# Start-up and tail scheduling of the expert pipeline: early table reads, a longer and later PE warm-up, reordered last pair

A Trainium2 kernel in raw Bass, reviewed for correctness before it was run.

## The reference

~~~python
import numpy as np
import jax
import jax.numpy as jnp
def _softmax(x, axis=-1):
    return jax.nn.softmax(x, axis=axis)
def _gelu(x):
    return jax.nn.gelu(x, approximate=True)
def _silu(x):
    return jax.nn.silu(x)
def _sigmoid(x):
    return jax.nn.sigmoid(x)
def _layernorm(x, axis=-1, eps=1e-05):
    m = jnp.mean(x, axis=axis, keepdims=True)
    v = jnp.var(x, axis=axis, keepdims=True)
    return (x - m) / jnp.sqrt(v + eps)
def _scatter_add(tgt, idx, src, axis=0):
    return tgt.at[idx].add(src)
def _segment_sum(src, seg, n):
    return jax.ops.segment_sum(src, seg, n)
kernel_name = 'mk_adaln_ffn_d1_seqx_r4_25146e'
def setup_inputs(seed: int=0):
    np.random.seed(seed)
    _w = jnp.asarray
    def _rec_inputs():
        import jax
        import jax.numpy as jnp
        _rk = jax.random.key(seed)
        x = -0.0003929 + 0.9999 * jax.random.normal(jax.random.fold_in(_rk, 1), (2, 1024, 256), jnp.float32)
        _lenS = 1024 - jax.random.randint(jax.random.fold_in(_rk, 7), (2,), 0, max(1, 1024 // 4) + 1, jnp.int32)
        _lenS2 = 1024 - jax.random.randint(jax.random.fold_in(_rk, 8), (2,), 0, max(1, 1024 // 4) + 1, jnp.int32)
        fside_Bx1x1024x16_0 = 0.00222621 + 0.99962 * jax.random.normal(jax.random.fold_in(_rk, 11), (2, 1, 256, 16), jnp.float32)
        cond_1024 = -0.00745576 + 0.997402 * jax.random.normal(jax.random.fold_in(_rk, 12), (2, 256), jnp.float32)
        return (x, fside_Bx1x1024x16_0, cond_1024)
    x, fside_Bx1x1024x16_0, cond_1024 = _rec_inputs()
    def _L0_cond_setup():
        import jax, jax.numpy as jnp
        import numpy as np
        B, F_, IN, OUT, R = (32, 128, 256, 256, 16)
        key = jax.random.key(seed)
        ks = jax.random.split(key, 6)
        x = jax.random.normal(ks[0], (B, F_, IN), dtype=jnp.float32)
        u = jax.random.normal(ks[1], (B, 1, OUT, R), dtype=jnp.float32)
        v = jax.random.normal(ks[2], (B, 1, IN, R), dtype=jnp.float32)
        b = jax.random.normal(ks[3], (B, 1, OUT), dtype=jnp.float32)
        lim = 1.0 / np.sqrt(IN)
        W = jax.random.uniform(ks[4], (OUT, IN), minval=-lim, maxval=lim, dtype=jnp.float32)
        fc_bias = jax.random.uniform(ks[5], (OUT,), minval=-lim, maxval=lim, dtype=jnp.float32)
        return {'x': x, 'u': u, 'v': v, 'b': b, 'W': W, 'fc_bias': fc_bias}
    _L0_cond_all = _L0_cond_setup()
    _L0_cond_in = {k: v for k, v in _L0_cond_all.items() if k in ('W', 'fc_bias')}
    del _L0_cond_all
    def _L0_ffn_setup():
        import jax, jax.numpy as jnp
        import numpy as np
        B, S, H = (4, 512, 256)
        E, K, INTER = (16, 2, 128)
        ALPHA, LIMIT = (1.702, 7.0)
        key = jax.random.key(seed)
        ks = jax.random.split(key, 6)
        return {'hidden_states': jax.random.normal(ks[0], (B, S, H), jnp.float32), 'router_weight': jax.random.normal(ks[1], (H, E), jnp.float32) * 0.02, 'gate_up_proj': jax.random.normal(ks[2], (E, H, 2 * INTER), jnp.float32) * 0.02, 'gate_up_proj_bias': jax.random.normal(ks[3], (E, 2 * INTER), jnp.float32) * 0.02, 'down_proj': jax.random.normal(ks[4], (E, INTER, H), jnp.float32) * 0.02, 'down_proj_bias': jax.random.normal(ks[5], (E, H), jnp.float32) * 0.02}
    _L0_ffn_all = _L0_ffn_setup()
    _L0_ffn_in = {k: v for k, v in _L0_ffn_all.items() if k in ('router_weight', 'gate_up_proj', 'gate_up_proj_bias', 'down_proj', 'down_proj_bias')}
    del _L0_ffn_all
    return {'x': x, 'fside_Bx1x1024x16_0': fside_Bx1x1024x16_0, 'cond_1024': cond_1024, 'L0_cond_W': _L0_cond_in['W'], 'L0_cond_fc_bias': _L0_cond_in['fc_bias'], 'L0_ffn_router_weight': _L0_ffn_in['router_weight'], 'L0_ffn_gate_up_proj': _L0_ffn_in['gate_up_proj'], 'L0_ffn_gate_up_proj_bias': _L0_ffn_in['gate_up_proj_bias'], 'L0_ffn_down_proj': _L0_ffn_in['down_proj'], 'L0_ffn_down_proj_bias': _L0_ffn_in['down_proj_bias']}
def reference(x, fside_Bx1x1024x16_0, cond_1024, L0_cond_W, L0_cond_fc_bias, L0_ffn_router_weight, L0_ffn_gate_up_proj, L0_ffn_gate_up_proj_bias, L0_ffn_down_proj, L0_ffn_down_proj_bias):
    import jax
    import jax.numpy as jnp
    def _L0_cond_ref(x, u, v, b, W, fc_bias):
        import jax, jax.numpy as jnp
        import numpy as np
        B, F_, IN, OUT, R = (32, 128, 256, 256, 16)
        inch = x.shape[-1]
        r = v.shape[-1]
        z1 = jnp.einsum('bfi,bir->bfr', x, v[:, 0]) / inch
        z = jnp.einsum('bfr,bor->bfo', z1, u[:, 0]) / r
        y = jnp.einsum('bfi,oi->bfo', x, W) + fc_bias + z + b
        return jax.nn.gelu(y, approximate=False)
    def _L0_ffn_ref(hidden_states, router_weight, gate_up_proj, gate_up_proj_bias, down_proj, down_proj_bias):
        import jax, jax.numpy as jnp
        import numpy as np
        B, S, H = (4, 512, 256)
        E, K, INTER = (16, 2, 128)
        ALPHA, LIMIT = (1.702, 7.0)
        b, s, h = hidden_states.shape
        x = hidden_states.reshape(-1, h)
        logits = x @ router_weight
        topk_w, topk_i = jax.lax.top_k(logits, K)
        topk_w = jax.nn.softmax(topk_w, axis=-1)
        one_hot = (topk_i[..., None] == jnp.arange(E)[None, None, :]).astype(topk_w.dtype)
        scores = jnp.einsum('tk,tke->te', topk_w, one_hot)
        gu = jnp.einsum('th,ehf->tef', x, gate_up_proj) + gate_up_proj_bias
        gate = gu[..., ::2]
        up = gu[..., 1::2]
        gate = jnp.minimum(gate, LIMIT)
        up = jnp.clip(up, -LIMIT, LIMIT)
        glu = gate * jax.nn.sigmoid(gate * ALPHA)
        act = (up + 1.0) * glu
        out = jnp.einsum('tei,eih,te->th', act, down_proj, scores)
        out = out + jnp.einsum('te,eh->th', scores, down_proj_bias)
        return out.reshape(b, s, h)
    x = x + _L0_ffn_ref(_L0_cond_ref(x, fside_Bx1x1024x16_0, fside_Bx1x1024x16_0, cond_1024[:, None, :], L0_cond_W, L0_cond_fc_bias), L0_ffn_router_weight, L0_ffn_gate_up_proj, L0_ffn_gate_up_proj_bias, L0_ffn_down_proj, L0_ffn_down_proj_bias)
    return x
_drawn_inputs = setup_inputs
def setup_inputs(seed=0):
    import zlib
    import numpy as np
    out = dict(_drawn_inputs(seed))
    spreads = {}
    factors = {'fside_Bx1x1024x16_0': 8.0,
     'L0_cond_W': 2.9,
     'L0_cond_fc_bias': 8.0,
     'L0_ffn_gate_up_proj_bias': 23.601,
     'L0_ffn_down_proj_bias': 4.153}
    for name, (base, spread) in spreads.items():
        noise = np.random.default_rng([zlib.crc32(name.encode()), seed]).standard_normal(out[name].shape)
        drawn = base * np.exp(spread * noise) if base else spread * noise
        out[name] = jnp.asarray(drawn.astype(out[name].dtype))
    for name, factor in factors.items():
        out[name] = (out[name] * factor).astype(out[name].dtype)
    return out
~~~

## The kernel before

This version passed the check below.

Parts that the change does not touch are left out, as marked.

~~~python
import concourse.bass as bass
from concourse import mybir
from contextlib import ExitStack
FP32 = mybir.dt.float32
FP32R = mybir.dt.float32r
BF16 = mybir.dt.bfloat16
U32 = mybir.dt.uint32
I32 = mybir.dt.int32
ALU = mybir.AluOpType
ACT = mybir.ActivationFunctionType
AX = mybir.AxisListType
ALPHA, LIMIT = 1.702, 7.0
SIG_MAX = 0.9999933036
def adaln_moe_ffn(nc, x, fside, cond, cond_w, fc_bias, router_w, gate_up, gate_up_bias, down, down_bias, out):
    P = 128
    B, S, H = x.shape
    R = fside.shape[3]
    E, _, F2 = gate_up.shape
    INTER = F2 // 2
    TOPK = 2
    T = B * S
    NT = T // P
    HC = H // P
    GT = 4
    NG = NT // GT
    GPB = NG // B
    MAX_BLOCKS = T * TOPK // P + E - 1
    PAIRS_IN_BODY = 4
    RING = 2 * PAIRS_IN_BODY
    ITERS = -(-MAX_BLOCKS // RING)
    NB = ITERS * RING
    REGION = T + P
    XROWS = E * REGION + P
    WE = 2
    WARM0, WARM1 = 14, 30
    PARTS = ("hi", "lo")
    SPLIT_AT = (0, 0, WE, 3 * WE, E)
    SPLIT_AFTER = [range(SPLIT_AT[g], SPLIT_AT[g + 1], WE) for g in range(NG)]
    RW = H + 1
    SKIP = T * TOPK
    E1 = E + 1
    x_v = x.rearrange("b (t p) h -> p (b t) h", p=P)
    out_v = out.rearrange("b (t p) h -> p (b t) h", p=P)
    xs = nc.dram_tensor("dispatched", (XROWS, RW), FP32, kind="Internal").ap()
    rs = nc.dram_tensor("pair_results", (T * TOPK, H), FP32, kind="Internal").ap()
    rs_v = rs.rearrange("(k t p) h -> p k t h", p=P, k=TOPK)
    ctx = ExitStack()
    with ctx:
        def sb(name, shape, dt=FP32):
            return ctx.enter_context(nc.sbuf_tensor(name, shape, dt))
        def sem(name):
            return ctx.enter_context(nc.semaphore(name))
        x_sb = sb("x_sb", [P, NT, H])
        fs_nat = sb("fs_nat", [P, B, HC, R])
        fcb = sb("fcb", [P, HC])
        cnd = sb("cnd", [P, B, HC])
        rw = sb("rw", [P, HC, E])
        wgu_raw = sb("wgu_raw", [P, E * HC * F2])
        wd_raw = sb("wd_raw", [P, E * H])
        wgu = {"hi": sb("wgu_hi", [P, E * HC * F2], FP32R), "lo": wgu_raw[:, :].bitcast(FP32R)}
        wd = {"hi": sb("wd_hi", [P, E * H], FP32R), "lo": wd_raw[:, :].bitcast(FP32R)}
        braw = sb("braw", [E, 2, F2])
        bsplit = {part: sb(f"bsplit_{part}", [E, 2, F2], FP32R) for part in PARTS}
        brow = sb("brow", [4, E * F2], FP32R)
        picksf = sb("picksf", [4, 2, P])
        picks = sb("picks", [4, 2, P], FP32R)
        ident = sb("ident", [P, P])
        tri = sb("tri", [P, P], BF16)
        trif = sb("trif", [E1, E1])
        ones_b = sb("ones_b", [P, P], BF16)
        ones_f = sb("ones_f", [E1, P])
        iota_e = sb("iota_e", [P, E])
        ebase = sb("ebase", [P, E])
        iota_blk = sb("iota_blk", [E1, NB])
        iota_cnt = sb("iota_cnt", [E1, NT])
        ecol = sb("ecol", [E1, 4])
        pad = sb("pad", [P, RW])
# ... lines 78 to 83 left out
        cbias = sb("cbias", [P, B, HC])
        yrow = sb("yrow", [P, NT, RW])
        lg = sb("lg", [P, NT, E])
        top = sb("top", [P, NT, 8])
        topi = sb("topi", [P, NT, 8], U32)
        mask = sb("mask", [P, GT, TOPK, E])
        multi = sb("multi", [P, GT, E1], BF16)
        gsum = sb("gsum", [P, NG, E1], BF16)
        rbase = sb("rbase", [P, GT, E])
        prod = sb("prod", [P, GT, TOPK, E])
        slot = sb("slot", [P, NT, TOPK], U32)
        ldif = sb("ldif", [P, NT])
        score = sb("score", [P, TOPK, NT])
        cnt = sb("cnt", [E1, 1])
        over = sb("over", [E1, NT])
        nblk = sb("nblk", [E1, 1])
        cexc = sb("cexc", [E1, 1])
# ... lines 101 to 106 left out
        table = sb("table", [1, 2, NB], I32)
        yg = sb("yg", [P, RING, RW])
        idx = sb("idx", [P, RING], U32)
        ygT = {part: sb(f"ygT_{part}", [P, 2, 2, HC, P], FP32R) for part in PARTS}
        sig, up1, gup, act = (room[:, n, :].rearrange("p (b j f) -> p b j f", b=2, j=2) for n in range(4))
        actT = {part: sb(f"actT_{part}", [P, 2, 2, P], FP32R) for part in PARTS}
        res = sb("res", [P, RING, H])
        xT = yg[:, :, :].rearrange("p a b -> p (a b)")[:, 0:2 * HC * GT * P].rearrange(
            "p (b c s) -> p b c s", b=2, c=HC)
        yT = res[:, :, :].rearrange("p a b -> p (a b)").rearrange("p (b c s) -> p b c s", b=2, c=HC)
        def second(t):
            return yg[:, t, 0:H] if t < RING else res[:, t - RING, :]
        bank = [ctx.enter_context(nc.psum_tensor(f"bank{i}", [P, 512], FP32)) for i in range(8)]
        s_ident0 = sem("s_ident0")
# ... lines 121 to 126 left out
        s_router_in = sem("s_router_in")
        s_x = [sem(f"s_x{g}") for g in range(NG)]
        s_w = [sem(f"s_w{n}") for n in range(E // WE)]
        s_whi = sem("s_whi")
# ... lines 131 to 137 left out
        s_eb = sem("s_eb")
        s_prefill = sem("s_prefill")
        s_fsT_ps = sem("s_fsT_ps")
        s_fsT = sem("s_fsT")
# ... lines 142 to 154 left out
        s_v = sem("s_v")
        s_first = [sem(f"s_first{g}") for g in range(NG)]
        s_second = sem("s_second")
        s_cnt = sem("s_cnt")
        s_nblk = sem("s_nblk")
        s_pre = sem("s_pre")
        s_own = sem("s_own")
        s_tab_ps = sem("s_tab_ps")
        s_table = sem("s_table")
        s_yg = [sem(f"s_yg{u}") for u in range(PAIRS_IN_BODY)]
        s_ygT_ps = sem("s_ygT_ps")
        s_yhi = sem("s_yhi")
# ... lines 167 to 174 left out
        s_res = sem("s_res")
        s_stored = [sem(f"s_stored{u}") for u in range(PAIRS_IN_BODY)]
        s_idx = sem("s_idx")
        s_dv = sem("s_dv")
        s_back = [sem(f"s_back{g}") for g in range(NG)]
        s_score = sem("s_score")
        s_ldif = sem("s_ldif")
# ... lines 182 to 194 left out
        def need(eng, semaphore, value):
            if not isinstance(value, int) or value > 0:
                eng.wait_ge(semaphore, value)
        def table_values(engine, row, start, n, top_value):
            return nc.values_load_multi_w_load_instructions(
                table[0:1, row, bass.ds(start, n)], engines=[engine], min_val=0, max_val=top_value,
                skip_runtime_bounds_check_because="the table's rows and experts come from counts that sum to "
                                                  "the number of pairs, whatever the inputs")[1]
        def earlier(i, u, n):
            return (i, u - n) if u >= n else (i - 1, u - n + PAIRS_IN_BODY)
        @block.sync
        def _(sp):
            sp.dma_start(fs_nat[:, :, :, :], fside.rearrange("b a (c p) r -> p (b a) c r", p=P)).then_inc(s_in, 16)
            sp.dma_start(w_nat[:, :, :], cond_w.rearrange("(c p) i -> p c i", p=P)).then_inc(s_in, 16)
            for g in range(NG):
                sp.dma_start(x_sb[:, g * GT:(g + 1) * GT, :], x_v[:, g * GT:(g + 1) * GT, :]).then_inc(s_x[g], 16)
            sp.dma_start(braw[:, 0, :], gate_up_bias).then_inc(s_eb, 16)
            sp.dma_start(braw[:, 1, :], down_bias).then_inc(s_eb, 16)
            def load_weights(e):
                gu, dn = slice(e * HC * F2, (e + WE) * HC * F2), slice(e * H, (e + WE) * H)
                sp.dma_start(wgu_raw[:, gu].rearrange("p (e c f) -> p (e c) f", c=HC, f=F2),
                             gate_up[e:e + WE, :, :].rearrange("e (c p) f -> p (e c) f", p=P)).then_inc(s_w[e // WE], 16)
                sp.dma_start(wd_raw[:, dn].rearrange("p (e h) -> p e h", h=H),
                             down[e:e + WE, :, :].rearrange("e p h -> p e h")).then_inc(s_w[e // WE], 16)
            for e in range(0, 3 * WE, WE):
                load_weights(e)
            sp.wait_ge(s_first[0], 16 * GT)
            for e in range(3 * WE, 5 * WE, WE):
                load_weights(e)
            sp.wait_ge(s_bsplit, 2)
            for row, (part, which) in enumerate((("hi", 0), ("lo", 0), ("hi", 1), ("lo", 1))):
                sp.dma_start(brow[row:row + 1, :].bitcast(FP32).rearrange("a (e f) -> a e f", e=E),
                             bsplit[part][:, which, :].bitcast(FP32)).then_inc(s_brow, 16)
            sp.wait_ge(s_first[1], 16 * GT)
            for e in range(5 * WE, E, WE):
                load_weights(e)
            sp.wait_ge(s_pad, 2)
            sp.wait_ge(s_first[2], 16 * GT)
            sp.dma_start(xs[0:E * REGION, :].rearrange("(e r) c -> r e c", r=REGION)[0:P, :, :],
                         pad[:, :].unsqueeze(1).broadcast_to([P, E, RW])).then_inc(s_prefill, 16)
            sp.dma_start(xs[E * REGION:XROWS, :], pad[:, :]).then_inc(s_prefill, 16)
            for g in range(NG):
                sp.wait_ge(s_first[g], 16 * GT)
            sp.wait_ge(s_second, 16 * NT)
            sp.wait_ge(s_prefill, 32)
            sp.wait_ge(s_table, 1)
            def load_blocks(i):
                rows = table_values(mybir.EngineType.SP, 0, i * RING, RING, XROWS - P)
                for r in range(RING):
                    if r % 2 == 0:
                        need(sp, s_idx, (i - 1) * PAIRS_IN_BODY + r // 2 + 1)
                    sp.dma_start(yg[:, r, :], xs[bass.ds(rows[r], P), :]).then_inc(s_yg[r // 2], 16)
            load_blocks(0)
            with sp.Fori(1, ITERS) as i:
                load_blocks(i)
            for u in range(PAIRS_IN_BODY):
                sp.wait_ge(s_stored[u], 32 * ITERS)
            for g in range(NG):
                ts = slice(g * GT, (g + 1) * GT)
                sp.dma_start(yrow[:, ts, 0:H], rs_v[:, 0, ts, :]).then_inc(s_back[g], 16)
                half, h0 = (yg[:, :, 0:H], g * GT) if g < NG // 2 else (res, g * GT - RING)
                sp.dma_start(half[:, h0:h0 + GT, :], rs_v[:, 1, ts, :]).then_inc(s_back[g], 16)
        @block.gpsimd
        def _(pool):
            nc.gpsimd.memset(ident[:, :], 0.0).then_inc(s_ident0, 1)
            pool.wait_ge(s_ident0, 1)
            nc.gpsimd.affine_select(out=ident[:, :], in_=ident[:, :], compare_op=ALU.not_equal, fill=1.0,
                                    base=0, pattern=[[-1, P]], channel_multiplier=1).then_inc(s_ident, 1)
            nc.gpsimd.memset(pad[:, 0:H], 0.0).then_inc(s_pad, 1)
            nc.gpsimd.iota(pad[:, H:RW].bitcast(I32), pattern=[[0, 1]], base=SKIP, channel_multiplier=0).then_inc(s_pad, 1)
            nc.gpsimd.memset(tri[:, :], 1.0).then_inc(s_const, 1)
            nc.gpsimd.memset(trif[:, :], 1.0).then_inc(s_const, 1)
            nc.gpsimd.memset(ones_b[:, :], 1.0).then_inc(s_const, 1)
            nc.gpsimd.memset(ones_f[:, :], 1.0).then_inc(s_const, 1)
            nc.gpsimd.memset(ecol[:, :], 0.0).then_inc(s_const, 1)
            nc.gpsimd.memset(picksf[:, :, :], 1.0).then_inc(s_const, 1)
            nc.gpsimd.iota(iota_e[:, :], pattern=[[1, E]], base=0, channel_multiplier=0,
                           allow_small_or_imprecise_dtypes=True).then_inc(s_const, 1)
            nc.gpsimd.iota(ebase[:, :], pattern=[[REGION, E]], base=P, channel_multiplier=0,
                           allow_small_or_imprecise_dtypes=True).then_inc(s_const, 1)
            nc.gpsimd.iota(iota_blk[:, :], pattern=[[1, NB]], base=0, channel_multiplier=0,
                           allow_small_or_imprecise_dtypes=True).then_inc(s_const, 1)
            nc.gpsimd.iota(iota_cnt[:, :], pattern=[[P, NT]], base=0, channel_multiplier=0,
                           allow_small_or_imprecise_dtypes=True).then_inc(s_const, 1)
            pool.wait_ge(s_const, 10)
            nc.gpsimd.affine_select(out=tri[:, :], in_=tri[:, :], compare_op=ALU.is_gt, fill=0.0,
                                    base=0, pattern=[[1, P]], channel_multiplier=-1).then_inc(s_const, 1)
            nc.gpsimd.affine_select(out=trif[:, :], in_=trif[:, :], compare_op=ALU.is_gt, fill=0.0,
                                    base=0, pattern=[[1, E1]], channel_multiplier=-1).then_inc(s_const, 1)
            nc.gpsimd.affine_select(out=picksf[:, 0, :], in_=picksf[:, 0, :], compare_op=ALU.is_gt, fill=0.0,
                                    base=2, pattern=[[0, P]], channel_multiplier=-1).then_inc(s_const, 1)
            nc.gpsimd.affine_select(out=picksf[:, 1, :], in_=picksf[:, 1, :], compare_op=ALU.is_ge, fill=0.0,
                                    base=-2, pattern=[[0, P]], channel_multiplier=1).then_inc(s_const, 1)
            nc.gpsimd.iota(ecol[:, 0:1], pattern=[[0, 1]], base=0, channel_multiplier=REGION,
                           allow_small_or_imprecise_dtypes=True).then_inc(s_const, 1)
            nc.gpsimd.affine_select(out=ecol[:, 1:2], in_=ecol[:, 1:2], compare_op=ALU.is_ge, fill=float(P),
                                    base=-E, pattern=[[0, 1]], channel_multiplier=1).then_inc(s_const, 1)
            nc.gpsimd.iota(ecol[:, 2:3], pattern=[[0, 1]], base=0, channel_multiplier=1,
                           allow_small_or_imprecise_dtypes=True).then_inc(s_const, 1)
            nc.gpsimd.affine_select(out=ecol[:, 3:4], in_=ecol[:, 3:4], compare_op=ALU.is_gt, fill=float(NB),
                                    base=E, pattern=[[0, 1]], channel_multiplier=-1).then_inc(s_const, 1)
            pool.wait_ge(s_const, 18)
            nc.gpsimd.affine_select(out=ecol[:, 2:3], in_=ecol[:, 2:3], compare_op=ALU.is_gt, fill=0.0,
                                    base=E, pattern=[[0, 1]], channel_multiplier=-1).then_inc(s_const, 1)
            nc.gpsimd.iota(yrow[:, :, H].bitcast(I32), pattern=[[P, NT]], base=0,
                           channel_multiplier=1).then_inc(s_dest, 1)
            def scatter(g, k, done):
                for t in range(g * GT, (g + 1) * GT):
                    nc.gpsimd.indirect_dma_start(
                        out=xs, out_offset=bass.IndirectOffsetOnAxis(ap=slot[:, t, k:k + 1], axis=0),
                        in_=yrow[:, t, :], in_offset=None).then_inc(done, 16)
            def second_choices(g):
                pool.wait_ge(s_first[g], 16 * GT)
                dest = yrow[:, g * GT:(g + 1) * GT, H].bitcast(I32)
                nc.gpsimd.tensor_scalar(dest, dest, float(T), None, ALU.add).then_inc(s_dest, 1)
                pool.wait_ge(s_dest, g + 2)
                scatter(g, 1, s_second)
            def first_choices(g):
                pool.wait_ge(s_slot, g + 1)
                pool.wait_ge(s_yn, 2 * (g + 1))
                scatter(g, 0, s_first[g])
            pool.wait_ge(s_dest, 1)
            first_choices(0)
            second_choices(0)
            first_choices(1)
            for g in range(1, NG - 1):
                first_choices(g + 1)
                second_choices(g)
            second_choices(NG - 1)
            last_row = pool.to_reg(T * TOPK - 1)
            pairs_wanted = pool.alloc_register("pairs_wanted")
            pool.reg_mov(pairs_wanted, 0)
            def store_blocks():
                for s in range(RING):
                    if s % 2 == 0:
                        pool.reg_add(pairs_wanted, pairs_wanted, 1)
                    pool.wait_ge(s_dest, NG + 1)
                    pool.wait_ge(s_res, pairs_wanted)
                    nc.gpsimd.indirect_dma_start(
                        out=rs, out_offset=bass.IndirectOffsetOnAxis(ap=idx[:, s:s + 1], axis=0),
                        in_=res[:, s, :], in_offset=None,
                        bounds_check=last_row, oob_is_err=False).then_inc(s_stored[s // 2], 16)
            with pool.Fori(0, ITERS):
                store_blocks()
        @block.scalar
        def _(act_e):
            act_e.dma_start(fcb[:, :], fc_bias.rearrange("(c p) -> p c", p=P),
                            allow_slow_non_contiguous=True).then_inc(s_bias_in, 16)
            for b in range(B):
                act_e.dma_start(cnd[:, b, :], cond[b, :].rearrange("(c p) -> p c", p=P),
                                allow_slow_non_contiguous=True).then_inc(s_bias_in, 16)
            act_e.dma_start(rw[:, :, :], router_w.rearrange("(c p) e -> p c e", p=P)).then_inc(s_router_in, 16)
            act_e.preload_act_table(ACT.Gelu)
# ... lines 348 to 353 left out
            act_e.wait_ge(s_cbias, 1)
            for g in range(NG):
                for oc in range(HC):
                    act_e.wait_ge(s_cond, g * HC + oc + 1)
# ... lines 358 to 368 left out
                    nc.scalar.activation(wgu["hi"][:, gu], wgu_raw[:, gu], ACT.Copy).then_inc(s_whi, 1)
                    nc.scalar.activation(wd["hi"][:, dn], wd_raw[:, dn], ACT.Copy).then_inc(s_whi, 1)
            act_e.wait_ge(s_ldif, 1)
            nc.scalar.activation(score[:, 0, :], ldif[:, :], ACT.Sigmoid).then_inc(s_score, 1)
            nc.scalar.activation(score[:, 1, :], ldif[:, :], ACT.Sigmoid, scale=-1.0).then_inc(s_score, 1)
            def y_hi(p, u):
                act_e.wait_ge(s_ygT_ps, p + 1)
                need(act_e, s_gu, p - 1)
                nc.scalar.activation(ygT["hi"][:, u % 2], ygT_ps[u % 2], ACT.Copy).then_inc(s_yhi, 1)
            def act_hi(p, u):
                act_e.wait_ge(s_actT_ps, p + 1)
                need(act_e, s_dn, p - 1)
                nc.scalar.activation(actT["hi"][:, u % 2], actT_ps[u % 2], ACT.Copy).then_inc(s_ahi, 1)
            def sigmoid(p, u):
                act_e.wait_ge(s_gu, p + 1)
                need(act_e, s_act, p - 1)
                nc.scalar.activation(sig[:, u % 2], gu_ps[u % 2][:, :, 0:F2:2], ACT.Sigmoid,
                                     scale=ALPHA).then_inc(s_sig, 1)
            def copy_res(i, u):
                act_e.wait_ge(s_dn, i * PAIRS_IN_BODY + u + 1)
                nc.scalar.activation(res[:, 2 * u:2 * u + 2, :], dn_ps[u % 2], ACT.Copy).then_inc(s_res, 1)
            def copy_index(i, u):
                need(act_e, s_stored[u], 32 * i)
                nc.scalar.copy(idx[:, 2 * u:2 * u + 2], yg[:, 2 * u:2 * u + 2, H].bitcast(U32)).then_inc(s_idx, 1)
            def experts(i, first=False, last=False):
                for u in range(PAIRS_IN_BODY):
                    p = i * PAIRS_IN_BODY + u
                    if not (last and u == PAIRS_IN_BODY - 1):
                        y_hi(p + 1, u + 1)
                    sigmoid(p, u)
                    if not (first and u == 0):
                        act_hi(p - 1, u - 1)
                    copy_index(i, u)
                    if not (first and u <= 1):
                        copy_res(*earlier(i, u, 2))
            y_hi(0, 0)
            experts(0, first=True)
            with act_e.Fori(1, ITERS - 1) as i:
                experts(i)
            experts(ITERS - 1, last=True)
            act_hi(ITERS * PAIRS_IN_BODY - 1, PAIRS_IN_BODY - 1)
            copy_res(ITERS - 1, PAIRS_IN_BODY - 2)
            copy_res(ITERS - 1, PAIRS_IN_BODY - 1)
            for t in range(0, NT, 2):
                act_e.wait_ge(s_sum, t + 2)
                act_e.dma_start(out_v[:, t:t + 2, :], x_sb[:, t:t + 2, :]).then_inc(s_out, 16)
            act_e.wait_ge(s_out, 16 * NT // 2)
        @block.tensor
        def _(pe):
            def warm_up(n, spare):
                for _ in range(n):
                    nc.tensor.transpose(spare[:, 0:P], ident[:, :], ident[:, :])
            pe.wait_ge(s_ident, 1)
            warm_up(WARM0, bank[3])
            pe.wait_ge(s_in, 32)
            for b in range(B):
                for c in range(HC):
                    last = nc.tensor.matmul(bank[4][0:R, (b * HC + c) * P:(b * HC + c + 1) * P],
                                            fs_nat[:, b, c, :], ident[:, :], start=True, stop=True)
            last.then_inc(s_fsT_ps, 1)
            for ic in range(HC):
                for oc in range(HC):
                    last = nc.tensor.transpose(bank[5][:, ic * H + oc * P:ic * H + (oc + 1) * P],
                                               w_nat[:, oc, ic * P:(ic + 1) * P], ident[:, :])
            last.then_inc(s_wT_ps, 1)
            def side_product(b):
                pe.wait_ge(s_fsT, 2)
                for ic in range(HC):
                    last = nc.tensor.matmul(bank[6 + b][:, ic * H:(ic + 1) * H], fsTs[:, b, ic * P:(ic + 1) * P],
                                            fsT[:, b, :], start=True, stop=True)
                last.then_inc(s_side_ps, 1)
            def transpose_x(g):
                pe.wait_ge(s_x[g], 16)
                for c in range(HC):
                    if g >= 1:
                        pe.wait_ge(s_xT, (g - 1) * HC + c + 1)
                    for q in range(GT):
                        last = nc.tensor.transpose(xT_ps[c][:, q * P:(q + 1) * P],
                                                   x_sb[:, g * GT + q, c * P:(c + 1) * P], ident[:, :])
                    last.then_inc(s_xT_ps, 1)
            def cond_product(g):
                pe.wait_ge(s_xT, (g + 1) * HC)
# ... lines 451 to 476 left out
            def ranks(g):
                pe.wait_ge(s_gsum, g + 1)
                if g >= 1:
                    pe.wait_ge(s_slot, g)
                nc.tensor.matmul(rank_ps, tri[:, :], multi[:, :, 0:E], start=True, stop=False)
                for q in range(GT - 1):
                    n = GT - 1 - q
                    last = nc.tensor.matmul(rank_ps[:, q + 1:GT, :], ones_b[:, :],
                                            multi[:, q:q + 1, 0:E].broadcast_to([P, n, E]),
                                            start=False, stop=(g == 0 and q == GT - 2))
                for j in range(g):
                    last = nc.tensor.matmul(rank_ps, ones_b[:, :], gsum[:, j:j + 1, 0:E].broadcast_to([P, GT, E]),
                                            start=False, stop=(j == g - 1))
                last.then_inc(s_rank, 1)
            transpose_x(0)
            side_product(0)
            side_product(1)
            pe.wait_ge(s_weff, 1)
            cond_product(0)
            transpose_x(1)
            pe.wait_ge(s_router_in, 16)
            pe.wait_ge(s_weff, B)
            pe.wait_ge(s_const, 19)
            for g in range(NG):
                logits(g)
                y_by_token(g)
                if g != 1:
                    ranks(g)
                if g + 1 < NG:
                    cond_product(g + 1)
                if g == 1:
                    ranks(g)
                if g + 2 < NG:
                    transpose_x(g + 2)
            pe.wait_ge(s_slot, NG)
            for g in range(NG):
                last = nc.tensor.matmul(bank[5][0:E1, 128:129], gsum[:, g, :], ones_b[:, 0:1],
                                        start=(g == 0), stop=(g == NG - 1))
            last.then_inc(s_cnt, 1)
            pe.wait_ge(s_nblk, 1)
            nc.tensor.matmul(bank[5][0:E1, 136:137], trif[:, :], nblk[:, :], start=True, stop=True).then_inc(s_pre, 1)
            pe.wait_ge(s_own, 1)
            nc.tensor.matmul(bank[5][0:1, 144:144 + NB], ones_f[:, 0:1], rowown[:, :], start=True, stop=True)
            nc.tensor.matmul(bank[5][0:1, 208:208 + NB], ecol[:, 2:3], owner[:, :],
                             start=True, stop=True).then_inc(s_tab_ps, 1)
            pe.wait_ge(s_table, 1)
            warm_up(WARM1, bank[4])
            pe.wait_ge(s_wlo, E // WE)
            pe.wait_ge(s_brow, 64)
            pe.wait_ge(s_picks, 1)
            pe.wait_ge(s_yn, 2 * NG)
            TERMS = (("hi", "hi"), ("hi", "lo"), ("lo", "hi"))
            def transpose_y(i, u):
                pe.wait_ge(s_yg[u], 32 * i + 32)
                for j in range(2):
                    for c in range(HC):
                        last = nc.tensor.transpose(ygT_ps[u % 2][:, j, c, :], yg[:, 2 * u + j, c * P:(c + 1) * P],
                                                   ident[:, :])
                last.then_inc(s_ygT_ps, 1)
            def gate_up_product(i, u, owners):
                pe.wait_ge(s_ylo, i * PAIRS_IN_BODY + u + 1)
                for j in range(2):
                    e = owners[j]
                    o = gu_ps[u % 2][:, j, :]
                    for c in range(HC):
                        for n, (yp, wp) in enumerate(TERMS):
                            nc.tensor.matmul(o, ygT[yp][:, u % 2, j, c, :],
                                             wgu[wp][:, bass.ds(e * (HC * F2) + c * F2, F2)],
                                             start=(c == 0 and n == 0), stop=False)
                    last = nc.tensor.matmul(o, picks[:, 0, :], brow[:, bass.ds(e * F2, F2)], start=False, stop=True)
                last.then_inc(s_gu, 1)
            def transpose_act(i, u):
                pe.wait_ge(s_act, i * PAIRS_IN_BODY + u + 1)
                for j in range(2):
                    last = nc.tensor.transpose(actT_ps[u % 2][:, j, :], act[:, u % 2, j, :], ident[:, :])
                last.then_inc(s_actT_ps, 1)
            def down_product(i, u, owners):
                p = i * PAIRS_IN_BODY + u
                pe.wait_ge(s_alo, p + 1)
                need(pe, s_res, p - 1)
                for j in range(2):
                    e = owners[j]
                    o = dn_ps[u % 2][:, j, :]
                    for n, (ap, wp) in enumerate(TERMS):
                        nc.tensor.matmul(o, actT[ap][:, u % 2, j, :], wd[wp][:, bass.ds(e * H, H)],
                                         start=(n == 0), stop=False)
                    last = nc.tensor.matmul(o, picks[:, 1, :], brow[:, bass.ds(e * H, H)], start=False, stop=True)
                last.then_inc(s_dn, 1)
            def experts(i, first=False, last=False):
                end = PAIRS_IN_BODY - 1
                back = 0 if first else 4
                owners = table_values(mybir.EngineType.PE, 1, i * RING - back, RING + back, E - 1)
                for u in range(PAIRS_IN_BODY):
                    if u < end:
                        transpose_y(i, u + 1)
                    elif not last:
                        transpose_y(i + 1, 0)
                    at = back + 2 * u
                    gate_up_product(i, u, owners[at:at + 2])
                    if not (first and u == 0):
                        transpose_act(*earlier(i, u, 1))
                    if not (first and u <= 1):
                        down_product(*earlier(i, u, 2), owners[at - 4:at - 2])
            transpose_y(0, 0)
            experts(0, first=True)
            with pe.Fori(1, ITERS - 1) as i:
                experts(i)
            experts(ITERS - 1, last=True)
            owners = table_values(mybir.EngineType.PE, 1, NB - 4, 4, E - 1)
            transpose_act(ITERS - 1, PAIRS_IN_BODY - 1)
            down_product(ITERS - 1, PAIRS_IN_BODY - 2, owners[0:2])
            down_product(ITERS - 1, PAIRS_IN_BODY - 1, owners[2:4])
        @block.vector
        def _(dve):
            own_steps = [0]
            def after(ins):
                own_steps[0] += 1
                ins.then_inc(s_v, 1)
                dve.wait_ge(s_v, own_steps[0])
            dve.wait_ge(s_fsT, 1)
            nc.vector.tensor_scalar(fsTs[:, :, :], fsT[:, :, :], 1.0 / (H * R), None, ALU.mult).then_inc(s_fsT, 1)
            dve.wait_ge(s_bias_in, 16 * (1 + B))
            for b in range(B):
                last = nc.vector.tensor_tensor(cbias[:, b, :], cnd[:, b, :], fcb[:, :], ALU.add)
            last.then_inc(s_cbias, 1)
            def add_side(b):
                dve.wait_ge(s_side_ps, b + 1)
                dve.wait_ge(s_wT, 1)
                nc.vector.tensor_tensor(weff[:, b, :, :], bank[6 + b][:, :].rearrange("p (c h) -> p c h", c=HC),
                                        wT[:, :, :], ALU.add).then_inc(s_weff, 1)
            def split_biases():
                dve.wait_ge(s_eb, 32)
                ups = braw[:, 0, 1:F2:2]
                after(nc.vector.tensor_scalar(ups, ups, 1.0, None, ALU.add))
                nc.vector.tensor_copy(bsplit["hi"][:, :, :], braw[:, :, :]).then_inc(s_bsplit, 1)
                dve.wait_ge(s_bsplit, 1)
                nc.vector.tensor_tensor(bsplit["lo"][:, :, :], braw[:, :, :], bsplit["hi"][:, :, :].bitcast(FP32),
                                        ALU.subtract).then_inc(s_bsplit, 1)
                nc.vector.tensor_copy(picks[:, :, :], picksf[:, :, :]).then_inc(s_picks, 1)
            def split_weights(g):
                for e in SPLIT_AFTER[g]:
                    dve.wait_ge(s_whi, 2 * (e // WE + 1))
                    gu, dn = slice(e * HC * F2, (e + WE) * HC * F2), slice(e * H, (e + WE) * H)
                    nc.vector.tensor_tensor(wgu["lo"][:, gu], wgu_raw[:, gu], wgu["hi"][:, gu].bitcast(FP32),
                                            ALU.subtract)
                    nc.vector.tensor_tensor(wd["lo"][:, dn], wd_raw[:, dn], wd["hi"][:, dn].bitcast(FP32),
                                            ALU.subtract).then_inc(s_wlo, 1)
            def copy_xT(g):
                for c in range(HC):
                    dve.wait_ge(s_xT_ps, g * HC + c + 1)
                    if g >= 2:
# ... lines 628 to 664 left out
            copy_xT(1)
            for g in range(NG):
                choose(g)
                if g == 1:
                    split_weights(g)
                place(g)
                if g == 0:
                    split_biases()
                if g + 2 < NG:
                    copy_xT(g + 2)
                if g == 2:
# ... lines 676 to 678 left out
            after(nc.vector.tensor_copy(cnt[:, :], bank[5][0:E1, 128:129]))
            after(nc.vector.tensor_scalar(over[:, :], iota_cnt[:, :], cnt[:, 0:1], None, ALU.is_lt))
            after(nc.vector.tensor_reduce(nblk[:, :], over[:, :], axis=AX.X, op=ALU.add))
            nc.vector.tensor_tensor(nblk[:, :], nblk[:, :], ecol[:, 3:4], ALU.add).then_inc(s_nblk, 1)
# ... lines 683 to 687 left out
            after(nc.vector.tensor_tensor(base[:, :], base[:, :], ecol[:, 0:1], ALU.add))
            after(nc.vector.tensor_scalar(started[:, :], iota_blk[:, :], cexc[:, 0:1], None, ALU.is_ge))
            after(nc.vector.scalar_tensor_tensor(owner[:, :], iota_blk[:, :], cinc[:, 0:1], started[:, :],
                                                 ALU.is_lt, ALU.mult))
# ... lines 692 to 696 left out
            after(nc.vector.tensor_copy(table[0:1, 0, :], bank[5][0:1, 144:144 + NB]))
            nc.vector.tensor_copy(table[0:1, 1, :], bank[5][0:1, 208:208 + NB]).then_inc(s_table, 1)
            split_weights(NG - 1)
            def y_lo(p, u):
                dve.wait_ge(s_yhi, p + 1)
# ... lines 702 to 707 left out
            def activate(p, u):
# ... lines 709 to 717 left out
                nc.vector.scalar_tensor_tensor(act[:, b], sig[:, b], SIG_MAX, gup[:, b],
                                               ALU.min, ALU.mult).then_inc(s_act, 1)
            def experts(i, first=False, last=False):
                for u in range(PAIRS_IN_BODY):
                    p = i * PAIRS_IN_BODY + u
                    if not (last and u == PAIRS_IN_BODY - 1):
                        y_lo(p + 1, u + 1)
                    activate(p, u)
                    if not (first and u == 0):
                        act_lo(p - 1, u - 1)
            y_lo(0, 0)
            experts(0, first=True)
            with dve.Fori(1, ITERS - 1) as i:
                experts(i)
            experts(ITERS - 1, last=True)
            act_lo(ITERS * PAIRS_IN_BODY - 1, PAIRS_IN_BODY - 1)
            dve.wait_ge(s_score, 2)
            for g in range(NG):
                dve.wait_ge(s_back[g], 16 * TOPK)
                for k in range(TOPK):
# ... lines 738 to 746 left out
_INS = ["x", "fside_Bx1x1024x16_0", "cond_1024", "L0_cond_W", "L0_cond_fc_bias", "L0_ffn_router_weight",
        "L0_ffn_gate_up_proj", "L0_ffn_gate_up_proj_bias", "L0_ffn_down_proj", "L0_ffn_down_proj_bias"]
def kernel(**inputs):
    import numpy as np
    import concourse.bacc as bacc
    from concourse.bass_utils import run_bass_kernel_spmd
    nc = bacc.Bacc("TRN2", target_bir_lowering=False, num_devices=1)
    arrays, args = {}, []
    for name in _INS:
        a = np.ascontiguousarray(inputs[name])
        arrays[f"in_{name}"] = a
        args.append(nc.dram_tensor(f"in_{name}", a.shape, mybir.dt.from_np(a.dtype), kind="ExternalInput").ap())
    shape = inputs["x"].shape
    out = nc.dram_tensor("out", shape, FP32, kind="ExternalOutput").ap()
# ... lines 761 to 764 left out
~~~

## The change

The change shortens the stretch between routing and the expert loop. SP and PE read their first block rows and expert numbers from `table` as soon as it is ready, so those register loads overlap the remaining scatters. The PE warm-up grows from 30 to 60 transposes and is held until most second-choice scatters have landed, so that the array is still warm when the first blocks arrive. At the end, the next-to-last pair's down product and result copy go ahead of the last pair's activation transpose and split.

~~~diff
--- before.py
+++ after.py
@@ -31,9 +31,9 @@
     NB = ITERS * RING
     REGION = T + P
     XROWS = E * REGION + P
     WE = 2
-    WARM0, WARM1 = 14, 30
+    WARM0, WARM1 = 14, 60
     PARTS = ("hi", "lo")
     SPLIT_AT = (0, 0, WE, 3 * WE, E)
     SPLIT_AFTER = [range(SPLIT_AT[g], SPLIT_AT[g + 1], WE) for g in range(NG)]
     RW = H + 1
@@ -232,20 +232,21 @@
             sp.wait_ge(s_first[2], 16 * GT)
             sp.dma_start(xs[0:E * REGION, :].rearrange("(e r) c -> r e c", r=REGION)[0:P, :, :],
                          pad[:, :].unsqueeze(1).broadcast_to([P, E, RW])).then_inc(s_prefill, 16)
             sp.dma_start(xs[E * REGION:XROWS, :], pad[:, :]).then_inc(s_prefill, 16)
-            for g in range(NG):
-                sp.wait_ge(s_first[g], 16 * GT)
-            sp.wait_ge(s_second, 16 * NT)
-            sp.wait_ge(s_prefill, 32)
-            sp.wait_ge(s_table, 1)
-            def load_blocks(i):
-                rows = table_values(mybir.EngineType.SP, 0, i * RING, RING, XROWS - P)
+            def load_blocks(i, rows=None):
+                rows = rows or table_values(mybir.EngineType.SP, 0, i * RING, RING, XROWS - P)
                 for r in range(RING):
                     if r % 2 == 0:
                         need(sp, s_idx, (i - 1) * PAIRS_IN_BODY + r // 2 + 1)
                     sp.dma_start(yg[:, r, :], xs[bass.ds(rows[r], P), :]).then_inc(s_yg[r // 2], 16)
-            load_blocks(0)
+            sp.wait_ge(s_table, 1)
+            rows = table_values(mybir.EngineType.SP, 0, 0, RING, XROWS - P)
+            sp.wait_ge(s_prefill, 32)
+            for g in range(NG):
+                sp.wait_ge(s_first[g], 16 * GT)
+            sp.wait_ge(s_second, 16 * NT)
+            load_blocks(0, rows)
             with sp.Fori(1, ITERS) as i:
                 load_blocks(i)
             for u in range(PAIRS_IN_BODY):
                 sp.wait_ge(s_stored[u], 32 * ITERS)
@@ -405,10 +406,10 @@
             experts(0, first=True)
             with act_e.Fori(1, ITERS - 1) as i:
                 experts(i)
             experts(ITERS - 1, last=True)
+            copy_res(ITERS - 1, PAIRS_IN_BODY - 2)
             act_hi(ITERS * PAIRS_IN_BODY - 1, PAIRS_IN_BODY - 1)
-            copy_res(ITERS - 1, PAIRS_IN_BODY - 2)
             copy_res(ITERS - 1, PAIRS_IN_BODY - 1)
             for t in range(0, NT, 2):
                 act_e.wait_ge(s_sum, t + 2)
                 act_e.dma_start(out_v[:, t:t + 2, :], x_sb[:, t:t + 2, :]).then_inc(s_out, 16)
@@ -519,8 +520,10 @@
             nc.tensor.matmul(bank[5][0:1, 144:144 + NB], ones_f[:, 0:1], rowown[:, :], start=True, stop=True)
             nc.tensor.matmul(bank[5][0:1, 208:208 + NB], ecol[:, 2:3], owner[:, :],
                              start=True, stop=True).then_inc(s_tab_ps, 1)
             pe.wait_ge(s_table, 1)
+            owners = table_values(mybir.EngineType.PE, 1, 0, RING, E - 1)
+            pe.wait_ge(s_second, 16 * (NT - GT))
             warm_up(WARM1, bank[4])
             pe.wait_ge(s_wlo, E // WE)
             pe.wait_ge(s_brow, 64)
             pe.wait_ge(s_picks, 1)
@@ -561,12 +564,12 @@
                         nc.tensor.matmul(o, actT[ap][:, u % 2, j, :], wd[wp][:, bass.ds(e * H, H)],
                                          start=(n == 0), stop=False)
                     last = nc.tensor.matmul(o, picks[:, 1, :], brow[:, bass.ds(e * H, H)], start=False, stop=True)
                 last.then_inc(s_dn, 1)
-            def experts(i, first=False, last=False):
+            def experts(i, owners=None, first=False, last=False):
                 end = PAIRS_IN_BODY - 1
                 back = 0 if first else 4
-                owners = table_values(mybir.EngineType.PE, 1, i * RING - back, RING + back, E - 1)
+                owners = owners or table_values(mybir.EngineType.PE, 1, i * RING - back, RING + back, E - 1)
                 for u in range(PAIRS_IN_BODY):
                     if u < end:
                         transpose_y(i, u + 1)
                     elif not last:
@@ -577,15 +580,15 @@
                         transpose_act(*earlier(i, u, 1))
                     if not (first and u <= 1):
                         down_product(*earlier(i, u, 2), owners[at - 4:at - 2])
             transpose_y(0, 0)
-            experts(0, first=True)
+            experts(0, owners, first=True)
             with pe.Fori(1, ITERS - 1) as i:
                 experts(i)
             experts(ITERS - 1, last=True)
             owners = table_values(mybir.EngineType.PE, 1, NB - 4, 4, E - 1)
+            down_product(ITERS - 1, PAIRS_IN_BODY - 2, owners[0:2])
             transpose_act(ITERS - 1, PAIRS_IN_BODY - 1)
-            down_product(ITERS - 1, PAIRS_IN_BODY - 2, owners[0:2])
             down_product(ITERS - 1, PAIRS_IN_BODY - 1, owners[2:4])
         @block.vector
         def _(dve):
             own_steps = [0]
~~~

## The check

The check is the build for the chip, then a run in the instruction-level simulator with its race detector on. The run must end, and the outputs must be finite and agree with the reference within bounds. The ways it can end:

A. it passes
B. a data race: two accesses to the same memory (SBUF, PSUM or DRAM) that nothing orders, a PSUM bank conflict among them
C. a semaphore race: a wait that different increments can meet, or an increment or clear that is not ordered with a wait and can change what the wait sees
D. deadlock or hang: instructions wait on each other for ever, whether the build finds the cycle, the simulator stops, or the run times out
E. NaN or inf turns up in an output or on the way
F. wrong values: finite, but they differ from the reference by more than the check allows
G. a read of memory that was never written or still holds another tile's data, or an access out of bounds
H. the build refuses the kernel: no space, an operand or instruction that the hardware rules do not allow, or a check of the builder such as low-precision accumulation
I. the chip stops the program with an error

## The review, before the run

Sizes: T=2048, NT=16, GT=4, NG=4, RING=8, ITERS=6, NB=48, so the last pair is p=23.

**1. The new PE wait on `s_second`.** `pe.wait_ge(s_second, 16 * (NT - GT))` waits for 192. The only increments are those of `scatter(g, 1, s_second)`: one indirect DMA per token tile, 16 each, 16 DMAs, 256 in all.

The Pool issue order is first 0, second 0, first 1, first 2, second 1, first 3, second 2, second 3. Before `second_choices(3)` the Pool waits on `s_first[3]` and `s_dest`. It never waits on `s_second`, so nothing requires the second-choice DMAs of groups 0 to 2 to be complete before group 3's four are issued. Groups 2 and 3 can be in flight together.

The Trainium skill's page "DMA: Bandwidth & Descriptors" says completion is not FIFO per issuing engine. It also says a shared semaphore can be filled by a later DMA's early engine completions. The value 192 can therefore be reached by any mix of the sixteen DMAs, not by the first twelve in particular.

The old code waited on this semaphore only at its full count, in `sp.wait_ge(s_second, 16 * NT)`. Where a partial stage mattered, it had separate semaphores: `s_first[g]`, `s_x[g]`, `s_w[n]`, `s_back[g]`, `s_yg[u]`, `s_stored[u]`. The new wait guards no data, so values would survive, but the semaphore's meaning at 192 is ambiguous. This place deserves the least trust.

**2. SP start.** `table_values` follows `sp.wait_ge(s_table, 1)`, and both table rows are written before that increment. Every wait that used to precede `load_blocks(0)` still precedes it: `s_table`, `s_prefill` 32, four `s_first`, `s_second` 256. Reuse of `yg` (also `xT`) and reads of `xs` keep their ordering. For i=0 the `s_idx` thresholds are -3 to 0, so `need` emits none. The loop call passes no rows and loads its own. Safe.

**3. PE owners.** The early call reads row 1, start 0, count 8, which matches the old first call with `back = 0`. Loop and last calls leave `owners=None` and load 12. Indexing by `at` is unchanged. Safe.

**4. Deadlock at the start.** Reaching 192 needs slots, the rows in `yrow` and Pool work, none of which needs PE after this point. PE's first `transpose_y` already depended on all 256 through SP. `s_table` does not depend on SP's later instructions. No cycle.

**5. Warm-up.** Sixty transposes still write `bank[4][:, 0:128]`, later than before and with more waits ahead of them. The bank's next PE use follows in PE order. Safe.

**6. Tail order.**
- `down_product(5,2)` is p=22. It needs `s_alo` 23, from `act_lo(22)` in the last DVE body, and `s_res` 21. ACT has already copied 22 pairs, 0 to 21. It can run before `transpose_act(23)`.
- ACT `copy_res(5,2)` needs `s_dn` 23, which that product supplies without anything from `act_hi(23)`.
- `act_hi(23)` then needs `s_actT_ps` 24 and `s_dn` 22. `down_product(23)` needs `s_alo` 24 and `s_res` 22. All are reached.
- `res[:, 4:6]` is free because `copy_index(5,2)` waited for `s_stored[2]` at 160.
- `transpose_act(23)` reuses `actT_ps[1]` after `down_product(21)`, whose `s_alo` wait covers the older readers.
- `copy_res(22)` may now overlap `transpose_act(23)`. A `dn_ps` pair is 2×256 fp32, a full 2 KiB bank, so it cannot share one with `actT_ps`.

**7. Numerics and build.** No arithmetic, dtype or shape changes. Register counts stay at 8, 12 and 4 values per load.

Chances: A 20%, B 4%, C 70%, D 2%, E 0.5%, F 1%, G 0.5%, H 1.5%, I 0.5%.

Forecast: C.

## The result

The version failed with a semaphore race.

~~~text
SemaphoreRace: PE (I-947) waits for semaphore $150 s_second >= 192, which can be met by Pool (I-304) (incremented it to 16), Pool (I-307) (incremented it to 32), Pool (I-310) (incremented it to 48), Pool (I-313) (incremented it to 64), Pool (I-347) (incremented it to 80), Pool (I-350) (incremented it to 96), Pool (I-353) (incremented it to 112), Pool (I-356) (incremented it to 128), Pool (I-376) (incremented it to 144), Pool (I-379) (incremented it to 160), Pool (I-382) (incremented it to 176), Pool (I-385) (incremented it to 192) and also by Pool (I-304) (incremented it to 16), Pool (I-307) (incremented it to 32), Pool (I-310) (incremented it to 48), Pool (I-313) (incremented it to 64), Pool (I-347) (incremented it to 80), Pool (I-350) (incremented it to 96), Pool (I-353) (incremented it to 112), Pool (I-356) (incremented it to 128), Pool (I-391) (incremented it to 208), Pool (I-394) (incremented it to 224), Pool (I-397) (incremented it to 240), Pool (I-400) (incremented it to 256): on hardware the wait may pass after either.
~~~

## The repair

A later version passed the same check. Against the failing version:

~~~diff
--- before.py
+++ after.py
@@ -516,19 +516,19 @@
             last.then_inc(s_cnt, 1)
             pe.wait_ge(s_nblk, 1)
             nc.tensor.matmul(bank[5][0:E1, 136:137], trif[:, :], nblk[:, :], start=True, stop=True).then_inc(s_pre, 1)
             pe.wait_ge(s_own, 1)
             nc.tensor.matmul(bank[5][0:1, 144:144 + NB], ones_f[:, 0:1], rowown[:, :], start=True, stop=True)
             nc.tensor.matmul(bank[5][0:1, 208:208 + NB], ecol[:, 2:3], owner[:, :],
                              start=True, stop=True).then_inc(s_tab_ps, 1)
             pe.wait_ge(s_table, 1)
             owners = table_values(mybir.EngineType.PE, 1, 0, RING, E - 1)
-            pe.wait_ge(s_second, 16 * (NT - GT))
+            pe.wait_ge(s_dest, NG + 1)
             warm_up(WARM1, bank[4])
             pe.wait_ge(s_wlo, E // WE)
             pe.wait_ge(s_brow, 64)
             pe.wait_ge(s_picks, 1)
             pe.wait_ge(s_yn, 2 * NG)
             TERMS = (("hi", "hi"), ("hi", "lo"), ("lo", "hi"))
             def transpose_y(i, u):
                 pe.wait_ge(s_yg[u], 32 * i + 32)
                 for j in range(2):
~~~

## Why

**The fault.** The version makes PE wait for part of a semaphore's total:

`pe.wait_ge(s_second, 16 * (NT - GT))`

With NT = 16 and GT = 4 the value is 192, out of a total of 16 × 16 = 256. Every increment comes from `scatter(g, 1, s_second)`. For each g it issues four indirect DMAs, and each adds 16 when it completes. All four groups share the one semaphore.

In Pool order the second choices are issued for groups 0, 1, 2 and 3. The tool's counts follow that order. I-304 to I-313 (16 to 64) are group 0, and I-347 to I-356 (80 to 128) are group 1. I-376 to I-385 (144 to 192) are group 2, and I-391 to I-400 (208 to 256) are group 3.

What separates group 3 from group 2 is the start of `second_choices(NG - 1)`: a wait on `s_first[3]`, a `tensor_scalar` and a wait on `s_dest`. None of these is a wait on `s_second`. The whole Pool block is printed, and it never waits on that semaphore. Group 3's DMAs can therefore be issued while group 2's are still in flight.

Twelve completions make 192, and the message names two sets:
- groups 0, 1 and 2;
- groups 0, 1 and 3, with group 2 still outstanding.

These are exactly the two lists in the message, which ends "on hardware the wait may pass after either". The numbers 208 to 256 in the second list are group 3's counts in program order, not the count at which that alternative would release PE.

SP's `sp.wait_ge(s_second, 16 * NT)` uses the same semaphore and is sound. It asks for all 256, which only all sixteen DMAs together can supply.

**The repair.** One line changes. The wait becomes `pe.wait_ge(s_dest, NG + 1)`. `s_dest` gets one increment from the `iota` on `yrow[:, :, H]` and one from the `tensor_scalar` in each of the four `second_choices` calls. That is five in all, so NG + 1 = 5 is the full count and only one set of increments can reach it. Pool also waits after each of these increments before it makes the next (`pool.wait_ge(s_dest, 1)`, then `pool.wait_ge(s_dest, g + 2)`), so they are in order.

This cures the ambiguity. It does not hold PE for the same event, however. The new wait says that group 3's first-choice scatters have landed and its destination column is updated, which is just before its second-choice scatters are issued. It does not say that the second-choice DMAs of groups 2 and 3 are complete. That is acceptable because the wait only times `warm_up(WARM1, bank[4])`. The blocks stay protected by SP's full waits and by `s_yg`.

**Not involved.** The 60 transposes, the early `table_values` on SP and PE, the `rows` and `owners` arguments and the reordered tail all remain in the version that passed.

**Not settled.** The message gives one alternative set. It does not say whether others, such as one lacking part of group 0, would also be reported. How much the start of the warm-up moves with the new wait is not shown.

## On a chip

Wrong values are unlikely: the wait only times the warm-up, the earlier version passed with no such wait, and block reads still depend on SP's full-count waits (from the code). The ambiguity itself is real, since the Trainium skill's page "DMA: Bandwidth & Descriptors" says that when DMAs in flight share one semaphore, a later DMA's early engine completions can fill the count, so on a chip the warm-up could start before the first twelve scatters are all complete. No chip run is shown.

## The review in hindsight

The forecast was right. The deciding step was to list the Pool issue order and then look for a Pool wait that would separate the groups: "It never waits on `s_second`, so nothing requires the second-choice DMAs of groups 0 to 2 to be complete before group 3's four are issued."

With 192 set against a total of 256, that settled the letter. The review also kept apart two questions that are easily merged. It said that the wait "guards no data, so values would survive", and still put the failure in the semaphore rather than in the output.

"Any mix of the sixteen DMAs" is wider than the message, which names one alternative, group 3 in place of group 2. No run shows the wider claim, and the code may narrow it: group 3 is issued after the wait on `s_first[3]`, whose scatters were issued after the second choices of groups 0 and 1. If increments land in issue order on each DMA engine, groups 0 and 1 are already counted by then. The other places it closed, namely the early table reads, the warm-up and the tail order, are unchanged in the version that passed.

## What to carry to other kernels

When a change adds a wait below a DMA semaphore's final count, list every DMA that increments it and ask whether a later one can be issued before the earlier ones have been waited for. If one that the value does not count can be, the value need not name a particular set of transfers, and the race detector can refuse it even where the wait guards no data. Wait for the full count, use one semaphore per stage, or, where only a point in time is wanted, wait on a semaphore whose increments are already ordered, as the repair did with `s_dest`.
